# A change to a kernel

A Trainium2 kernel in raw Bass. Each change is traced through the code before it is run; then its result is given, and at the end why.

## The inputs

From the reference program:

~~~python
kernel_name = 'mk_adj_ffn_d1_adj_r2_f9a23a'
~~~

The reference program's inputs, by name, type and shape:

~~~text
x: float32 [64, 128, 128]
adj: int32 [128, 128]
L0_gnn_W: float32 [4, 128, 32]
L0_gnn_a: float32 [4, 64]
L0_ffn_Wr: float32 [128, 8]
L0_ffn_br: float32 [8]
L0_ffn_W1: float32 [8, 128, 256]
L0_ffn_b1: float32 [8, 256]
L0_ffn_W2: float32 [8, 256, 128]
L0_ffn_b2: float32 [8, 128]
L0_ffn_gamma: float32 [128]
L0_ffn_beta: float32 [128]
~~~

## The kernel

This version passes the check below. Parts that the changes do not touch are left out, as marked.

~~~python
from contextlib import ExitStack
import concourse.bass as bass
from concourse import mybir
F32 = mybir.dt.float32
BF16 = mybir.dt.bfloat16
U32 = mybir.dt.uint32
I32 = mybir.dt.int32
ALU = mybir.AluOpType
ACT = mybir.ActivationFunctionType
AX = mybir.AxisListType
P = 128
HEADS, HS = 4, 32
COLS = HS + 2
WHC = HEADS * COLS
PARTS = 3
GRP = 4
EPS = 1e-5
ALPHA = 0.2
MASK = -float(2 ** 53)
R_EI, R_HOT, R_EJ, R_MAX = 0, PARTS, PARTS + PARTS * HEADS, 2 * PARTS + PARTS * HEADS
def gat_moe_kernel(nc, x, adj, gat_w, gat_a, wr, br, w1, b1, w2, b2, gamma, beta,
                   ident_c, select_c, onehot_c, ej_dram, em_dram, id_dram, tw_dram, out):
    NB = x.shape[0]
    E, _, FF = w1.shape
    FC = FF // P
    GROUPS = NB // GRP
    HALF = NB // 2
    HCOLS = HALF * HEADS
    CAP = float(-(-NB * P * 5 // (4 * E)))
    SLOTW = FF + FC
    with ExitStack() as ctx:
        def sb(name, shape, dt=F32):
            return ctx.enter_context(nc.sbuf_tensor(name, shape, dt))
        def sem(name):
            return ctx.enter_context(nc.semaphore(name))
        X = sb("X", [P, NB * P])
        WH = sb("WH", [P, NB * WHC])
        ROWS = sb("ROWS", [P, NB * 512], BF16)
        LX = sb("LX", [P, NB * P], BF16)
        ident = sb("ident", [P, P])
        identb = sb("identb", [P, P], BF16)
        ident4 = sb("ident4", [P, 512], BF16)
        mask4 = sb("mask4", [P, 512], BF16)
        selects = sb("selects", [P, 3 * P], BF16)
        sel_ej, sel_max, sel_b2 = (selects[:, P * n:P * n + P] for n in range(3))
        wx = sb("wx", [P, WHC])
        stats = sb("stats", [P, 2, GRP * 6])
        mv = sb("mv", [P, 2, GRP * 2])
        rstd = sb("rstd", [P, 2, GRP])
        mv2 = sb("mv2", [P, NB * 2])
        rstd2 = sb("rstd2", [P, NB])
        neg_half = sb("neg_half", [P, GRP])
        slot_a = sb("slot_a", [P, 2, 512])
        slot_b = sb("slot_b", [P, 2, 512])
        mx = sb("mx", [P, NB * HEADS])
        parts = sb("parts", [P, 2 * PARTS, P], BF16)
# ... lines 57 to 66 left out
        zs = sb("zs", [P, 2, 512])
        zsum = sb("zsum", [P, NB])
        onehotf, selectf = lre[:, 0, :], lre[:, 1, 0:3 * P]
        abc, wa = dif[:, 0, 0:2 * P], dif[:, 1, 0:2 * P]
        onehot = prb[:, 0, 0:256].bitcast(BF16)
        adji, maskf = hexp[:, 0, 0:P].bitcast(I32), hexp[:, 1, 0:P]
        table_at = 0
        def table(words, rows=NB * 3 // 4):
# ... lines 75 to 93 left out
        ones = sb("ones", [P, P])
        ids = sb("ids", [1, 2 * NB], U32)
        wtok = sb("wtok", [P, 2 * NB])
        PS = ctx.enter_context(nc.psum_tensor("PS", [P, 8, 512], F32))
        ld_x = [sem("ld_x0"), sem("ld_x1")]
        ld_c, ld_adj, ld_w, ld_f = sem("ld_c"), sem("ld_adj"), sem("ld_w"), sem("ld_f")
        setup_done = sem("setup_done")
        zeroed, hot_cast, hot_laid = sem("zeroed"), sem("hot_cast"), sem("hot_laid")
        consts, chain, wx_ready, ones_set = sem("consts"), sem("chain"), sem("wx_ready"), sem("ones_set")
        b1_turned, b1_laid = sem("b1_turned"), sem("b1_laid")
        b2_parts, b2_zero, b2_laid = sem("b2_parts"), sem("b2_zero"), sem("b2_laid")
        a_stats, a_mv, a_rstd = sem("a_stats"), sem("a_mv"), sem("a_rstd")
        a_xn, a_xnT, a_xT, a_wh, a_kept = sem("a_xn"), sem("a_xnT"), sem("a_xT"), sem("a_wh"), sem("a_kept")
        s_parts, s_turned, s_kept = sem("s_parts"), sem("s_turned"), sem("s_kept")
        ej_out, ej_rows, em_out, em_rows = sem("ej_out"), sem("ej_rows"), sem("em_out"), sem("em_rows")
        t_ps, t_mx = sem("t_ps"), sem("t_mx")
        x_ps, x_mp, x_l, x_d, x_p, x_av = (sem(f"x_{n}") for n in ("ps", "mp", "l", "d", "p", "av"))
        x_rec, x_hn, x_hm, x_he, x_el, x_x1 = (sem(f"x_{n}") for n in ("rec", "hn", "hm", "he", "el", "x1"))
        x_st, x_mv, x_kmv, x_keep, x_rs, x_z, x_zt, x_ze, x_zm = (
            sem(f"x_{n}") for n in ("st", "mv", "kmv", "keep", "rs", "z", "zt", "ze", "zm"))
        r_mm, r_sub, r_exp, r_top, r_dram, r_load = (sem(f"r_{n}") for n in ("mm", "sub", "exp", "top", "dram", "load"))
        f_w, f_h, f_g, f_p, f_z, f_r1, f_r, f_st = (
            sem(f"f_{n}") for n in ("w", "h", "g", "p", "z", "r1", "r", "st"))
        f_mv, f_rs, f_y, f_xb, f_o = (sem(f"f_{n}") for n in ("mv", "rs", "y", "xb", "o"))
        stored = [sem("stored0"), sem("stored1")]
        ln_x = X[:, :]
        def wait(eng, s, n):
            if isinstance(n, int) and n <= 0:
                return
            eng.wait_ge(s, n)
        def wait_apart(eng, s, n):
            if not isinstance(n, int):
                eng.reg_alu(counts[eng], n - 1, 1, ALU.add)
                n = counts[eng]
                eng.wait_ge(setup_done, 1)
                eng.wait_ge(setup_done, 1)
            wait(eng, s, n)
        def groups(eng, step, lo, hi, peel, drain):
            for n in range(lo, lo + peel):
                step(n, n % 2)
            with eng.Fori((lo + peel) // 2, hi // 2) as i:
                for q in range(2):
                    step(i * 2 + q, q)
            for n in range(hi, hi + drain):
                step(n, n % 2)
        def due(n, lo=0, hi=GROUPS):
            return not isinstance(n, int) or lo <= n < hi
        def at(n, width, count=1):
            return bass.ds(n * width, width * count)
        def batches(tile, b, count=GRP):
            return tile[:, at(b, P, count)]
# ... lines 145 to 149 left out
        def y_of(q, k, j):
            return PS[:, 4 + 2 * q + k // 2, ((k % 2) * 2 + j) * P:((k % 2) * 2 + j + 1) * P]
        def hid(k):
            return prb[:, k, :] if k < 2 else hexp[:, k - 2, :]
# ... lines 154 to 157 left out
        block = ctx.enter_context(nc.Block())
        @block.sync
        def _(sp):
            for c in range(2):
                b = c * HALF
                sp.dma_start(ln_x[:, b * P:(b + HALF) * P].rearrange("p (b f) -> p b f", f=P),
                             x[b:b + HALF].rearrange("b p f -> p b f")).then_inc(ld_x[c], 16)
                if c == 0:
                    sp.dma_start(wx[:, :].rearrange("p (h c) -> p h c", c=COLS)[:, :, 0:HS],
                                 gat_w.rearrange("h f d -> f h d")).then_inc(ld_w, 16)
                    sp.dma_start(abc[:, :], gat_a.rearrange("h d -> (h d)").partition_broadcast(P)).then_inc(ld_w, 16)
                    sp.dma_start(ident[:, :], ident_c).then_inc(ld_c, 16)
                    sp.dma_start(selectf[:, :], select_c).then_inc(ld_c, 16)
                    sp.dma_start(onehotf[:, :], onehot_c).then_inc(ld_c, 16)
                    sp.dma_start(adji[:, :], adj).then_inc(ld_adj, 16)
            sp.wait_ge(hot_cast, 1)
            sp.wait_ge(zeroed, 2)
            hot = onehot[R_HOT:R_EJ, :].unsqueeze(1).to_broadcast([R_EJ - R_HOT, NB, 512])
            sp.dma_start(ROWS[R_HOT:R_EJ, :].rearrange("p (b c) -> p b c", c=512), hot).then_inc(hot_laid, 16)
            for c in range(2):
                rows = slice(c * HCOLS, (c + 1) * HCOLS)
                sp.wait_ge(s_kept, c + 1)
                sp.dma_start(ej_dram[:, rows, :].rearrange("p r t -> r p t"), partsT[:, 0:PARTS, :]).then_inc(ej_out, 16)
                sp.wait_ge(ej_out, 16 * (c + 1))
                sp.dma_start(ROWS[R_EJ:R_MAX, c * HALF * 512:(c + 1) * HALF * 512],
                             ej_dram[:, rows, :].rearrange("p r t -> p (r t)")).then_inc(ej_rows, 16)
                for p in range(PARTS):
                    r0 = R_HOT + HEADS * p
                    sp.dma_start(LX[r0:r0 + HEADS, c * HALF * P:(c + 1) * HALF * P].rearrange("h (b t) -> h b t", t=P),
                                 ej_dram[p, rows, :].rearrange("(b h) t -> h b t", h=HEADS)).then_inc(ej_rows, 16)
            for c in range(2):
                rows = slice(c * HCOLS, (c + 1) * HCOLS)
                cols = slice(c * HALF * 512, (c + 1) * HALF * 512)
# ... lines 191 to 193 left out
                for k, r0 in ((0, R_EI), (1, R_MAX)):
                    sp.dma_start(ROWS[r0:r0 + PARTS, cols],
                                 em_dram[PARTS * k:PARTS * k + PARTS, rows, :].rearrange("p r t -> p (r t)")
                                 ).then_inc(em_rows, 16)
            sp.wait_ge(x_mp, NB * 3 // 4)
            sp.dma_start(b2f[:, :], b2.rearrange("e d -> (e d)").partition_broadcast(1)).then_inc(ld_f, 16)
            sp.dma_start(b1rows[:, :], b1.rearrange("e (c p) -> (e c) p", p=P)).then_inc(ld_f, 16)
            sp.dma_start(wrt[:, :], wr).then_inc(ld_f, 16)
# ... lines 202 to 226 left out
        def _(pool):
            as3 = lambda v: v.rearrange("p (b f) -> p b f", f=P)
            def inverse_std(n, q, done):
                nc.gpsimd.tensor_scalar(rstd[:, q, :], mv[:, q, 1:2 * GRP:2], EPS, None, ALU.add).then_inc(done, 1)
                wait(pool, done, 2 * n + 1)
                nc.gpsimd.tensor_tensor(rstd[:, q, :], rstd[:, q, :], neg_half[:, :], ALU.pow).then_inc(done, 1)
            def normalise(n, dst, mean, inv, done):
                wide = lambda v: v.unsqueeze(2).to_broadcast([P, GRP, P])
                nc.gpsimd.tensor_tensor(as3(dst), as3(batches(X, n * GRP)), wide(mean), ALU.subtract).then_inc(done, 1)
                wait_apart(pool, done, 2 * n + 1)
                nc.gpsimd.tensor_tensor(as3(dst), as3(dst), wide(inv), ALU.mult).then_inc(done, 1)
            rows32 = ROWS[:, :].bitcast(U32)
            nc.gpsimd.memset(neg_half[:, :], -0.5).then_inc(setup_done, 1)
            pool.wait_ge(setup_done, 1)
            nc.gpsimd.memset(rows32[:, NB * 128:], 0).then_inc(zeroed, 1)
            def a_step(n, q):
                wait_apart(pool, a_mv, GRP * (n + 1))
                inverse_std(n, q, a_rstd)
                wait(pool, a_rstd, 2 * (n + 1))
                wait_apart(pool, a_xnT, n - 1)
                normalise(n, slot_a[:, q, :], mv[:, q, 0:2 * GRP:2], rstd[:, q, :], a_xn)
            groups(pool, a_step, 0, GROUPS, 2, 0)
            def x_step(n, q):
                if due(n - 2):
                    g = n - 2
                    wait_apart(pool, x_el, g + 1)
                    nc.gpsimd.tensor_tensor(batches(X, g * GRP), batches(X, g * GRP), elu[:, q, :],
                                            ALU.add).then_inc(x_x1, 1)
                    wait_apart(pool, x_mv, GRP * (g + 1))
                    inverse_std(g, q, x_rs)
                    wait(pool, x_rs, 2 * (g + 1))
                    wait_apart(pool, x_zt, g - 1)
                    normalise(g, zs[:, q, :], mv[:, q, 0:2 * GRP:2], rstd[:, q, :], x_z)
                    nc.gpsimd.tensor_copy(rstd2[:, at(g, GRP)], rstd[:, q, :]).then_inc(x_keep, 1)
# ... lines 261 to 277 left out
        def _(dve):
            linked = [0]
            def link(ins):
                linked[0] += 1
                ins.then_inc(chain, 1)
                dve.wait_ge(chain, linked[0])
            rows32 = ROWS[:, :].bitcast(U32)
            nc.vector.memset(LX[:, :].bitcast(U32), 0).then_inc(ones_set, 1)
            dve.wait_ge(ones_set, 1)
            nc.vector.memset(LX[0:PARTS, :], 1.0).then_inc(ones_set, 1)
            nc.vector.memset(rows32[:, 0:NB * 128], 0).then_inc(zeroed, 1)
            nc.vector.memset(ones[:, :], 1.0).then_inc(ones_set, 1)
            dve.wait_ge(ld_c, 48)
            nc.vector.tensor_copy(identb[:, :], ident[:, :]).then_inc(consts, 1)
            nc.vector.tensor_copy(ident4[:, :].rearrange("p (r c) -> p r c", c=P),
# ... lines 293 to 307 left out
            def group_stats(n, q, source, done, done_mv, read, used, uses):
                wait(dve, read, GRP * (n - 1))
                for k in range(GRP):
                    nc.vector.bn_stats(stats[:, q, 6 * k:6 * k + 6], source(k)).then_inc(done, 1)
                wait(dve, done, GRP * (n + 1))
                wait_apart(dve, used, uses)
                for k in range(GRP):
                    nc.vector.bn_aggr(mv[:, q, 2 * k:2 * k + 2], stats[:, q, 6 * k:6 * k + 6]).then_inc(done_mv, 1)
            def a_step(n, q):
                if isinstance(n, int) and n == 0:
                    dve.wait_ge(ld_x[0], 16)
                    dve.wait_ge(ld_x[1], 16)
                group_stats(n, q, lambda k: batches(X, n * GRP + k, 1), a_stats, a_mv, a_mv, a_xn, 2 * (n - 1))
            groups(dve, a_step, 0, GROUPS, 2, 0)
            def split(values, first):
                v3 = lambda v: v.rearrange("p (n o) -> p n o", o=1)
                link(nc.vector.tensor_copy(v3(parts[:, first, :]), values))
                link(nc.vector.tensor_tensor(v3(res1[:, :]), values, v3(parts[:, first, :]), ALU.subtract))
                link(nc.vector.tensor_copy(parts[:, first + 1, :], res1[:, :]))
                nc.vector.tensor_tensor(parts[:, first + 2, :], res1[:, :], parts[:, first + 1, :],
                                        ALU.subtract).then_inc(s_parts, 1)
            for c in range(2):
                dve.wait_ge(a_kept, GROUPS * (c + 1))
                if c:
                    dve.wait_ge(s_turned, c)
# ... lines 333 to 337 left out
                nc.vector.tensor_copy(partsT[:, 0:PARTS, :].rearrange("p a b -> p (a b)"),
                                      PS[:, 7, 0:PARTS * P // 2].bitcast(BF16)).then_inc(s_kept, 1)
                link(nc.vector.memset(ej, 1.0))
            def t_step(n, q):
                for k in range(GRP):
                    b = n * GRP + k
                    wait(dve, t_ps, b + 1)
                    nc.vector.tensor_reduce(mx[:, at(b, HEADS)], PS[:, k, :].rearrange("p (h j) -> p h j", j=P),
                                            AX.X, ALU.max).then_inc(t_mx, 1)
            groups(dve, t_step, 0, GROUPS, 2, 0)
            for c in range(2):
                dve.wait_ge(t_mx, NB)
                dve.wait_ge(s_turned, 2 + c)
                s3 = lambda v: v.rearrange("p (n o) -> p n o", o=1)
                mc = mx[:, c * HCOLS:(c + 1) * HCOLS]
# ... lines 353 to 355 left out
                link(nc.vector.scalar_tensor_tensor(lr, top, 1 / ALPHA, top, ALU.mult, ALU.max))
                link(nc.vector.scalar_tensor_tensor(rmax, mc, MASK / 2, lr, ALU.is_ge, ALU.mult))
                link(nc.vector.tensor_scalar(low, mc, MASK / 2, -MASK, ALU.is_lt, ALU.mult))
                link(nc.vector.tensor_tensor(s3(eir), s3(low), ei, ALU.add))
                split(s3(eir), 0)
                dve.wait_ge(s_parts, 2 + 2 * c + 1)
                split(s3(rmax), PARTS)
                dve.wait_ge(s_turned, 2 + c + 1)
                dve.wait_ge(ej_out if c == 0 else em_out, 32 if c == 0 else 16)
                nc.vector.tensor_copy(partsT[:, :, :].rearrange("p a b -> p (a b)"),
                                      PS[:, 7, 0:PARTS * P].bitcast(BF16)).then_inc(s_kept, 1)
            def pair(u, half, g, q):
                bank = 4 + half
                avp = PS[:, bank, 0:2 * HEADS * (HS + 1)].rearrange("p (n c) -> p n c", c=HS + 1)
                wait(dve, x_av, 2 * u + 2)
                if not isinstance(u, int) or u >= 2:
                    wait(dve, x_hn, u - 1)
                nc.vector.reciprocal(rec[:, half, :].rearrange("p (n o) -> p n o", o=1), avp[:, :, HS:HS + 1]).then_inc(x_rec, 1)
                wait(dve, x_rec, u + 1)
                if half == 0:
                    wait(dve, x_el, g - 1)
                nc.vector.tensor_tensor(
                    slot_a[:, q, half * 256:half * 256 + 256].rearrange("p (n d) -> p n d", d=HS), avp[:, :, 0:HS],
                    rec[:, half, :].unsqueeze(2).to_broadcast([P, 2 * HEADS, HS]), ALU.mult).then_inc(x_hn, 1)
            def x_step(n, q):
                for k in range(GRP):
                    b = n * GRP + k
                    if due(n):
                        wait(dve, x_l, b + 1)
                        wait(dve, x_mp, b + 1)
                        wait(dve, x_p, b - 1)
                        nc.vector.tensor_tensor(dif[:, k % 2, :], lre[:, k % 2, :], PS[:, 2 + k % 2, :],
                                                ALU.add).then_inc(x_d, 1)
                    if k == 0 and due(n - 1):
                        pair(2 * n - 2, 0, n - 1, 1 - q)
                    if k == 0 and due(n - 2):
                        g = n - 2
                        wait(dve, x_he, g + 1)
                        wait(dve, x_x1, g - 1)
                        nc.vector.scalar_tensor_tensor(elu[:, q, :], hexp[:, q, :], -1.0, slot_a[:, q, :],
                                                       ALU.add, ALU.max).then_inc(x_el, 1)
                    if k == 1 and due(n - 4):
                        g = n - 4
                        wait(dve, x_ze, g + 1)
                        zt = WH[:, at(g, GRP * WHC)].rearrange("p (b c) -> p b c", c=WHC)[:, :, 0:P]
                        nc.vector.tensor_reduce(zsum[:, at(g, GRP)], zt, AX.X, ALU.add).then_inc(x_zm, 1)
                    if k == 2 and due(n - 1):
                        pair(2 * n - 1, 1, n - 1, 1 - q)
                        wait(dve, x_hn, 2 * n)
                        wait(dve, x_he, n - 2)
                        nc.vector.tensor_scalar(slot_b[:, 1 - q, :], slot_a[:, 1 - q, :], 0.0, None,
                                                ALU.min).then_inc(x_hm, 1)
                    if k == 3 and due(n - 2):
                        g = n - 2
                        wait(dve, x_x1, g + 1)
                        group_stats(g, q, lambda j: batches(X, g * GRP + j, 1), x_st, x_mv, x_mv, x_keep, g - 1)
                        wait(dve, x_mv, GRP * (g + 1))
                        nc.vector.tensor_copy(mv2[:, at(g, 2 * GRP)], mv[:, q, :]).then_inc(x_kmv, 1)
# ... lines 414 to 498 left out
            groups(dve, f_step, 0, GROUPS, 4, 2)
        @block.scalar
        def _(act):
            nc.scalar.preload_act_table(ACT.Exp)
            def a_step(n, q):
                if due(n):
                    wait(act, a_xnT, n + 1)
                    wait(act, a_wh, n - 1)
                    nc.scalar.activation(slot_b[:, q, :], PS[:, q, :], ACT.Identity).then_inc(a_xT, 1)
                if due(n - 1):
                    g, r = n - 1, 1 - q
                    wait(act, a_wh, g + 1)
                    for j in range(2):
                        nc.scalar.activation(WH[:, at(g * 2 + j, 2 * WHC)], PS[:, 2 + 2 * r + j, 0:2 * WHC],
                                             ACT.Identity).then_inc(a_kept, 1)
            groups(act, a_step, 0, GROUPS, 2, 1)
            def x_step(n, q):
                for k in range(GRP):
                    b = n * GRP + k
                    if due(n):
                        wait(act, x_ps, b + 1)
                        wait(act, x_d, b - 1)
                        nc.scalar.activation(lre[:, k % 2, :], PS[:, k % 2, :], ACT.Relu,
                                             scale=1 / ALPHA - 1).then_inc(x_l, 1)
                    if not isinstance(b, int) or 1 <= b <= NB:
                        wait(act, x_d, b)
                        wait(act, x_av, b - 2)
                        nc.scalar.activation(prb[:, (k + 1) % 2, :], dif[:, (k + 1) % 2, :], ACT.Exp,
                                             scale=ALPHA).then_inc(x_p, 1)
                    if k == 3 and due(n - 1):
                        wait(act, x_hm, n)
                        wait(act, x_el, n - 2)
                        nc.scalar.activation(hexp[:, 1 - q, :], slot_b[:, 1 - q, :], ACT.Exp).then_inc(x_he, 1)
                    if k == 3 and due(n - 3):
                        g, r = n - 3, 1 - q
                        wait(act, x_zt, g + 1)
                        zt = WH[:, at(g, GRP * WHC)].rearrange("p (b c) -> p b c", c=WHC)[:, :, 0:P]
                        nc.scalar.activation(zt, PS[:, 6 + r, :].rearrange("p (b f) -> p b f", f=P),
                                             ACT.Identity).then_inc(x_ze, 1)
# ... lines 538 to 567 left out
        def _(pe):
            pe.wait_ge(ld_c, 48)
            pe.wait_ge(wx_ready, 2)
            def a_step(n, q):
                if due(n):
                    wait(pe, a_xn, 2 * (n + 1))
                    wait(pe, a_xT, n - 1)
                    for k in range(GRP):
                        last = nc.tensor.transpose(PS[:, q, k * P:k * P + P], slot_a[:, q, k * P:k * P + P], ident[:, :])
                    last.then_inc(a_xnT, 1)
                if due(n - 1):
                    g, r = n - 1, 1 - q
                    wait(pe, a_xT, g + 1)
                    wait(pe, a_kept, 2 * (g - 1))
                    for k in range(GRP):
                        last = nc.tensor.matmul(PS[:, 2 + 2 * r + k // 2, (k % 2) * WHC:(k % 2 + 1) * WHC],
                                                slot_b[:, r, k * P:k * P + P], wx[:, :], start=True, stop=True)
                    last.then_inc(a_wh, 1)
            groups(pe, a_step, 0, GROUPS, 2, 1)
            def turn(count):
                psb = PS[:, 7, :].bitcast(BF16)
                for p in range(count):
                    last = nc.tensor.transpose(psb[:, p * P:p * P + P], parts[:, p, :], identb[:, :])
                last.then_inc(s_turned, 1)
            pe.wait_ge(consts, 4)
            for c in range(2):
                pe.wait_ge(s_parts, c + 1)
                wait(pe, s_kept, c)
                turn(PARTS)
            pe.wait_ge(hot_laid, 16)
            pe.wait_ge(ej_rows, 16 * 8)
            def t_step(n, q):
                for k in range(GRP):
                    b = n * GRP + k
                    wait(pe, t_mx, b - 3)
                    if isinstance(b, int) and b < GRP:
                        pe.wait_ge(a_kept, 2 * GROUPS)
                    nc.tensor.matmul(PS[:, k, :], identb[:, :], mask4[:, :], start=True, stop=False)
                    nc.tensor.matmul(PS[:, k, :], sel_ej, ROWS[:, at(b, 512)], start=False, stop=True).then_inc(t_ps, 1)
            groups(pe, t_step, 0, GROUPS, 2, 0)
            for c in range(2):
                pe.wait_ge(s_parts, 2 + 2 * (c + 1))
                pe.wait_ge(s_kept, 2 + c)
                turn(2 * PARTS)
            pe.wait_ge(s_kept, 4)
            pe.wait_ge(em_rows, 16 * 4)
            pe.wait_ge(ones_set, 3)
            pe.wait_ge(t_mx, NB)
            def attend(b, k, half, bank):
                wait(pe, x_p, b + 1)
                for h in range(HEADS):
                    o = half * HEADS * (HS + 1) + h * (HS + 1)
                    v = WH[:, bass.ds(b * WHC + h * COLS, HS + 1)]
                    last = nc.tensor.matmul(PS[:, bank, o:o + HS + 1], prb[:, k % 2, h * P:h * P + P], v,
                                            start=True, stop=True)
                last.then_inc(x_av, 1)
            def x_step(n, q):
                for k in range(GRP):
                    b = n * GRP + k
                    if due(n):
                        wait(pe, x_l, b - 1)
                        nc.tensor.matmul(PS[:, k % 2, :], mask4[:, 0:P], ident4[:, :], start=True, stop=False)
                        nc.tensor.matmul(PS[:, k % 2, :], LX[:, at(b, P)], ROWS[:, at(b, 512)],
                                         start=False, stop=True).then_inc(x_ps, 1)
                        wait(pe, x_d, b - 1)
                        nc.tensor.matmul(PS[:, 2 + k % 2, :], mask4[:, 0:P], ident4[:, :], start=True, stop=False)
                        nc.tensor.matmul(PS[:, 2 + k % 2, :], LX[:, at(b, P)], ROWS[:, at(b, 512)], start=False, stop=False)
                        nc.tensor.matmul(PS[:, 2 + k % 2, :], sel_max, ROWS[:, at(b, 512)],
                                         start=False, stop=True).then_inc(x_mp, 1)
                    if not isinstance(b, int) or 2 <= b < NB + 2:
                        if k < 2:
                            if k == 0:
                                wait(pe, x_hn, 2 * n - 2)
                            attend(b - 2, k, k % 2, 5)
                        else:
                            if k == 2:
                                wait(pe, x_hn, 2 * n - 1)
                            attend(b - 2, k, k % 2, 4)
                if due(n - 3):
                    g, r = n - 3, 1 - q
                    wait(pe, x_z, 2 * (g + 1))
                    wait(pe, x_ze, g - 1)
                    for k in range(GRP):
                        last = nc.tensor.transpose(PS[:, 6 + r, k * P:k * P + P], zs[:, r, k * P:k * P + P], ident[:, :])
                    last.then_inc(x_zt, 1)
            groups(pe, x_step, 0, GROUPS, 4, 4)
            pe.wait_ge(x_d, NB)
            pe.wait_ge(ld_f, 16 * (7 + FC))
# ... lines 656 to 659 left out
            nc.tensor.matmul(PS[0:NB, 1, 0:E], ones[0:NB, 0:NB], rt[:, 2, :], start=True, stop=True).then_inc(r_mm, 1)
            pe.wait_ge(r_load, 32)
            pe.wait_ge(b2_laid, 16)
            def f_step(n, q):
                for k in range(GRP):
                    if due(n):
                        b = n * GRP + k
# ... lines 667 to 693 left out
def constants(heads, parts):
    import numpy as np
    select = np.zeros((P, 3 * P), np.float32)
    select[R_EJ:R_EJ + parts, 0:P] = 1
    select[R_MAX:R_MAX + parts, P:2 * P] = -1
    select[0:parts, 2 * P:3 * P] = 1
    onehot = np.zeros((P, heads * P), np.float32)
    for p in range(parts):
        for h in range(heads):
            onehot[R_HOT + heads * p + h, h * P:(h + 1) * P] = 1
    return {"c_ident": np.eye(P, dtype=np.float32), "c_select": select, "c_onehot": onehot}
_INS = ["x", "adj", "L0_gnn_W", "L0_gnn_a", "L0_ffn_Wr", "L0_ffn_br", "L0_ffn_W1", "L0_ffn_b1", "L0_ffn_W2",
        "L0_ffn_b2", "L0_ffn_gamma", "L0_ffn_beta"]
def kernel(**inputs):
# ... lines 708 to 713 left out
    for name in _INS:
        a = _np.ascontiguousarray(inputs[name])
        arrays[f"in_{name}"] = a
        args.append(nc.dram_tensor(f"in_{name}", a.shape, _mybir.dt.from_np(a.dtype), kind="ExternalInput").ap())
    for name, a in constants(HEADS, PARTS).items():
        arrays[name] = a
        args.append(nc.dram_tensor(name, a.shape, _mybir.dt.from_np(a.dtype), kind="ExternalInput").ap())
    nb = inputs["x"].shape[0]
    for name, shape, dt in (("ej_dram", (PARTS, nb * HEADS, P), BF16), ("em_dram", (2 * PARTS, nb * HEADS, P), BF16),
                            ("id_dram", (nb, 2), U32), ("tw_dram", (nb, 2), F32)):
        args.append(nc.dram_tensor(name, shape, dt, kind="Internal").ap())
    args.append(nc.dram_tensor("out_0", (nb, P, P), F32, kind="ExternalOutput").ap())
# ... lines 726 to 729 left out
~~~

## The check

Each version is built for the chip and then run in the instruction-level simulator with its race detector on. The run must end, and the outputs must be finite and agree with the reference within bounds. A version can fail by a data race, a semaphore race, a deadlock, NaN or inf, wrong values, a read of memory that it has not written, or a refusal by the build. The simulator fills memory that was never written with NaN and refuses most reads of bytes that still belong to an earlier tile.

## Change 1, to the kernel above

~~~diff
--- before.py
+++ after.py
@@ -17,7 +17,7 @@
 EPS = 1e-5
 ALPHA = 0.2
 MASK = -float(2 ** 53)
-R_EI, R_HOT, R_EJ, R_MAX = 0, PARTS, PARTS + PARTS * HEADS, 2 * PARTS + PARTS * HEADS
+R_EJ, R_EI, R_HOT, R_MAX = 0, PARTS, 2 * PARTS, 2 * PARTS + PARTS * HEADS
 def gat_moe_kernel(nc, x, adj, gat_w, gat_a, wr, br, w1, b1, w2, b2, gamma, beta,
                    ident_c, select_c, onehot_c, ej_dram, em_dram, id_dram, tw_dram, out):
     NB = x.shape[0]
@@ -25,9 +25,11 @@
     FC = FF // P
     GROUPS = NB // GRP
     HALF = NB // 2
+    HG = GROUPS // 2
     HCOLS = HALF * HEADS
     CAP = float(-(-NB * P * 5 // (4 * E)))
     SLOTW = FF + FC
+    X_LOADS = ((0, 2 * GRP), (2 * GRP, HALF), (HALF, NB))
     with ExitStack() as ctx:
         def sb(name, shape, dt=F32):
             return ctx.enter_context(nc.sbuf_tensor(name, shape, dt))
@@ -50,6 +52,7 @@
         mv2 = sb("mv2", [P, NB * 2])
         rstd2 = sb("rstd2", [P, NB])
         neg_half = sb("neg_half", [P, GRP])
+        zero = sb("zero", [P, 1])
         slot_a = sb("slot_a", [P, 2, 512])
         slot_b = sb("slot_b", [P, 2, 512])
         mx = sb("mx", [P, NB * HEADS])
@@ -95,15 +98,17 @@
         ids = sb("ids", [1, 2 * NB], U32)
         wtok = sb("wtok", [P, 2 * NB])
         PS = ctx.enter_context(nc.psum_tensor("PS", [P, 8, 512], F32))
-        ld_x = [sem("ld_x0"), sem("ld_x1")]
+        ld_x = [sem(f"ld_x{n}") for n in range(len(X_LOADS))]
         ld_c, ld_adj, ld_w, ld_f = sem("ld_c"), sem("ld_adj"), sem("ld_w"), sem("ld_f")
         setup_done = sem("setup_done")
         zeroed, hot_cast, hot_laid = sem("zeroed"), sem("hot_cast"), sem("hot_laid")
         consts, chain, wx_ready, ones_set = sem("consts"), sem("chain"), sem("wx_ready"), sem("ones_set")
+        lx_zeroed, zero_set = sem("lx_zeroed"), sem("zero_set")
         b1_turned, b1_laid = sem("b1_turned"), sem("b1_laid")
         b2_parts, b2_zero, b2_laid = sem("b2_parts"), sem("b2_zero"), sem("b2_laid")
         a_stats, a_mv, a_rstd = sem("a_stats"), sem("a_mv"), sem("a_rstd")
-        a_xn, a_xnT, a_xT, a_wh, a_kept = sem("a_xn"), sem("a_xnT"), sem("a_xT"), sem("a_wh"), sem("a_kept")
+        a_xn_v, a_xn_p = sem("a_xn_v"), sem("a_xn_p")
+        a_xnT, a_xT, a_wh, a_kept = sem("a_xnT"), sem("a_xT"), sem("a_wh"), sem("a_kept")
         s_parts, s_turned, s_kept = sem("s_parts"), sem("s_turned"), sem("s_kept")
         ej_out, ej_rows, em_out, em_rows = sem("ej_out"), sem("ej_rows"), sem("em_out"), sem("em_rows")
         t_ps, t_mx = sem("t_ps"), sem("t_mx")
@@ -116,7 +121,8 @@
             sem(f"f_{n}") for n in ("w", "h", "g", "p", "z", "r1", "r", "st"))
         f_mv, f_rs, f_y, f_xb, f_o = (sem(f"f_{n}") for n in ("mv", "rs", "y", "xb", "o"))
         stored = [sem("stored0"), sem("stored1")]
-        ln_x = X[:, :]
+        ZSUM = 2 * HEADS * (HS + 1)
+        VB = GRP // 2
         def wait(eng, s, n):
             if isinstance(n, int) and n <= 0:
                 return
@@ -128,9 +134,11 @@
                 eng.wait_ge(setup_done, 1)
                 eng.wait_ge(setup_done, 1)
             wait(eng, s, n)
-        def groups(eng, step, lo, hi, peel, drain):
+        def groups(eng, step, lo, hi, peel, drain, between=None):
             for n in range(lo, lo + peel):
                 step(n, n % 2)
+            if between:
+                between()
             with eng.Fori((lo + peel) // 2, hi // 2) as i:
                 for q in range(2):
                     step(i * 2 + q, q)
@@ -158,28 +166,22 @@
         block = ctx.enter_context(nc.Block())
         @block.sync
         def _(sp):
-            for c in range(2):
-                b = c * HALF
-                sp.dma_start(ln_x[:, b * P:(b + HALF) * P].rearrange("p (b f) -> p b f", f=P),
-                             x[b:b + HALF].rearrange("b p f -> p b f")).then_inc(ld_x[c], 16)
-                if c == 0:
-                    sp.dma_start(wx[:, :].rearrange("p (h c) -> p h c", c=COLS)[:, :, 0:HS],
-                                 gat_w.rearrange("h f d -> f h d")).then_inc(ld_w, 16)
-                    sp.dma_start(abc[:, :], gat_a.rearrange("h d -> (h d)").partition_broadcast(P)).then_inc(ld_w, 16)
-                    sp.dma_start(ident[:, :], ident_c).then_inc(ld_c, 16)
-                    sp.dma_start(selectf[:, :], select_c).then_inc(ld_c, 16)
-                    sp.dma_start(onehotf[:, :], onehot_c).then_inc(ld_c, 16)
-                    sp.dma_start(adji[:, :], adj).then_inc(ld_adj, 16)
+            for c, (b, e) in enumerate(X_LOADS):
+                sp.dma_start(X[:, b * P:e * P].rearrange("p (b f) -> p b f", f=P),
+                             x[b:e].rearrange("b p f -> p b f")).then_inc(ld_x[c], 16)
             sp.wait_ge(hot_cast, 1)
             sp.wait_ge(zeroed, 2)
-            hot = onehot[R_HOT:R_EJ, :].unsqueeze(1).to_broadcast([R_EJ - R_HOT, NB, 512])
-            sp.dma_start(ROWS[R_HOT:R_EJ, :].rearrange("p (b c) -> p b c", c=512), hot).then_inc(hot_laid, 16)
+            hot = onehot[R_HOT:R_MAX, :].unsqueeze(1).to_broadcast([R_MAX - R_HOT, NB, 512])
+            sp.dma_start(ROWS[R_HOT:R_MAX, :].rearrange("p (b c) -> p b c", c=512), hot).then_inc(hot_laid, 16)
+            sp.wait_ge(lx_zeroed, 1)
+            one = onehot[R_EI:R_HOT, 0:P].unsqueeze(1).to_broadcast([PARTS, NB, P])
+            sp.dma_start(LX[R_EI:R_HOT, :].rearrange("p (b c) -> p b c", c=P), one).then_inc(hot_laid, 16)
             for c in range(2):
                 rows = slice(c * HCOLS, (c + 1) * HCOLS)
                 sp.wait_ge(s_kept, c + 1)
                 sp.dma_start(ej_dram[:, rows, :].rearrange("p r t -> r p t"), partsT[:, 0:PARTS, :]).then_inc(ej_out, 16)
                 sp.wait_ge(ej_out, 16 * (c + 1))
-                sp.dma_start(ROWS[R_EJ:R_MAX, c * HALF * 512:(c + 1) * HALF * 512],
+                sp.dma_start(ROWS[R_EJ:R_EI, c * HALF * 512:(c + 1) * HALF * 512],
                              ej_dram[:, rows, :].rearrange("p r t -> p (r t)")).then_inc(ej_rows, 16)
                 for p in range(PARTS):
                     r0 = R_HOT + HEADS * p
@@ -230,21 +232,24 @@
                 nc.gpsimd.tensor_scalar(rstd[:, q, :], mv[:, q, 1:2 * GRP:2], EPS, None, ALU.add).then_inc(done, 1)
                 wait(pool, done, 2 * n + 1)
                 nc.gpsimd.tensor_tensor(rstd[:, q, :], rstd[:, q, :], neg_half[:, :], ALU.pow).then_inc(done, 1)
-            def normalise(n, dst, mean, inv, done):
-                wide = lambda v: v.unsqueeze(2).to_broadcast([P, GRP, P])
-                nc.gpsimd.tensor_tensor(as3(dst), as3(batches(X, n * GRP)), wide(mean), ALU.subtract).then_inc(done, 1)
+            def normalise(n, dst, mean, inv, done, first=0):
+                wide = lambda v: v.unsqueeze(2).to_broadcast([P, GRP - first, P])
+                nc.gpsimd.tensor_tensor(as3(dst), as3(batches(X, n * GRP + first, GRP - first)), wide(mean),
+                                        ALU.subtract).then_inc(done, 1)
                 wait_apart(pool, done, 2 * n + 1)
                 nc.gpsimd.tensor_tensor(as3(dst), as3(dst), wide(inv), ALU.mult).then_inc(done, 1)
             rows32 = ROWS[:, :].bitcast(U32)
             nc.gpsimd.memset(neg_half[:, :], -0.5).then_inc(setup_done, 1)
+            nc.gpsimd.memset(zero[:, :], 0.0).then_inc(zero_set, 1)
             pool.wait_ge(setup_done, 1)
             nc.gpsimd.memset(rows32[:, NB * 128:], 0).then_inc(zeroed, 1)
             def a_step(n, q):
+                wait(pool, a_xn_v, VB * (n - 1))
                 wait_apart(pool, a_mv, GRP * (n + 1))
                 inverse_std(n, q, a_rstd)
                 wait(pool, a_rstd, 2 * (n + 1))
                 wait_apart(pool, a_xnT, n - 1)
-                normalise(n, slot_a[:, q, :], mv[:, q, 0:2 * GRP:2], rstd[:, q, :], a_xn)
+                normalise(n, slot_a[:, q, VB * P:], mv[:, q, 2 * VB:2 * GRP:2], rstd[:, q, VB:], a_xn_p, VB)
             groups(pool, a_step, 0, GROUPS, 2, 0)
             def x_step(n, q):
                 if due(n - 2):
@@ -281,11 +286,7 @@
                 linked[0] += 1
                 ins.then_inc(chain, 1)
                 dve.wait_ge(chain, linked[0])
-            rows32 = ROWS[:, :].bitcast(U32)
-            nc.vector.memset(LX[:, :].bitcast(U32), 0).then_inc(ones_set, 1)
-            dve.wait_ge(ones_set, 1)
-            nc.vector.memset(LX[0:PARTS, :], 1.0).then_inc(ones_set, 1)
-            nc.vector.memset(rows32[:, 0:NB * 128], 0).then_inc(zeroed, 1)
+            nc.vector.memset(LX[:, :].bitcast(U32), 0).then_inc(lx_zeroed, 1)
             nc.vector.memset(ones[:, :], 1.0).then_inc(ones_set, 1)
             dve.wait_ge(ld_c, 48)
             nc.vector.tensor_copy(identb[:, :], ident[:, :]).then_inc(consts, 1)
@@ -314,11 +315,18 @@
                 for k in range(GRP):
                     nc.vector.bn_aggr(mv[:, q, 2 * k:2 * k + 2], stats[:, q, 6 * k:6 * k + 6]).then_inc(done_mv, 1)
             def a_step(n, q):
-                if isinstance(n, int) and n == 0:
-                    dve.wait_ge(ld_x[0], 16)
-                    dve.wait_ge(ld_x[1], 16)
-                group_stats(n, q, lambda k: batches(X, n * GRP + k, 1), a_stats, a_mv, a_mv, a_xn, 2 * (n - 1))
-            groups(dve, a_step, 0, GROUPS, 2, 0)
+                for c, (b, _) in enumerate(X_LOADS):
+                    if isinstance(n, int) and n * GRP == b:
+                        dve.wait_ge(ld_x[c], 16)
+                if due(n):
+                    group_stats(n, q, lambda k: batches(X, n * GRP + k, 1), a_stats, a_mv, a_mv, a_xn_p, 2 * (n - 1))
+                if due(n - 1):
+                    wait(dve, a_xnT, n - 2)
+                    wait_apart(dve, a_rstd, 2 * n)
+                    for k in range(VB):
+                        nc.vector.tensor_scalar(slot_a[:, 1 - q, k * P:k * P + P], batches(X, (n - 1) * GRP + k, 1),
+                                                mv[:, 1 - q, 2 * k:2 * k + 1], rstd[:, 1 - q, k:k + 1], ALU.subtract,
+                                                ALU.mult).then_inc(a_xn_v, 1)
             def split(values, first):
                 v3 = lambda v: v.rearrange("p (n o) -> p n o", o=1)
                 link(nc.vector.tensor_copy(v3(parts[:, first, :]), values))
@@ -326,7 +334,7 @@
                 link(nc.vector.tensor_copy(parts[:, first + 1, :], res1[:, :]))
                 nc.vector.tensor_tensor(parts[:, first + 2, :], res1[:, :], parts[:, first + 1, :],
                                         ALU.subtract).then_inc(s_parts, 1)
-            for c in range(2):
+            def ej_parts(c):
                 dve.wait_ge(a_kept, GROUPS * (c + 1))
                 if c:
                     dve.wait_ge(s_turned, c)
@@ -338,15 +346,17 @@
                 nc.vector.tensor_copy(partsT[:, 0:PARTS, :].rearrange("p a b -> p (a b)"),
                                       PS[:, 7, 0:PARTS * P // 2].bitcast(BF16)).then_inc(s_kept, 1)
                 link(nc.vector.memset(ej, 1.0))
+            groups(dve, a_step, 0, HG, 4, 0)
+            groups(dve, a_step, HG, GROUPS, 4, 1, between=lambda: ej_parts(0))
+            ej_parts(1)
             def t_step(n, q):
                 for k in range(GRP):
                     b = n * GRP + k
                     wait(dve, t_ps, b + 1)
                     nc.vector.tensor_reduce(mx[:, at(b, HEADS)], PS[:, k, :].rearrange("p (h j) -> p h j", j=P),
                                             AX.X, ALU.max).then_inc(t_mx, 1)
-            groups(dve, t_step, 0, GROUPS, 2, 0)
-            for c in range(2):
-                dve.wait_ge(t_mx, NB)
+            def em_parts(c):
+                dve.wait_ge(t_mx, HALF * (c + 1))
                 dve.wait_ge(s_turned, 2 + c)
                 s3 = lambda v: v.rearrange("p (n o) -> p n o", o=1)
                 mc = mx[:, c * HCOLS:(c + 1) * HCOLS]
@@ -356,18 +366,29 @@
                 link(nc.vector.scalar_tensor_tensor(lr, top, 1 / ALPHA, top, ALU.mult, ALU.max))
                 link(nc.vector.scalar_tensor_tensor(rmax, mc, MASK / 2, lr, ALU.is_ge, ALU.mult))
                 link(nc.vector.tensor_scalar(low, mc, MASK / 2, -MASK, ALU.is_lt, ALU.mult))
+                link(nc.vector.scalar_tensor_tensor(rmax, low, 1 / ALPHA - 1, rmax, ALU.mult, ALU.add))
                 link(nc.vector.tensor_tensor(s3(eir), s3(low), ei, ALU.add))
                 split(s3(eir), 0)
                 dve.wait_ge(s_parts, 2 + 2 * c + 1)
                 split(s3(rmax), PARTS)
+            def em_keep(c):
                 dve.wait_ge(s_turned, 2 + c + 1)
                 dve.wait_ge(ej_out if c == 0 else em_out, 32 if c == 0 else 16)
                 nc.vector.tensor_copy(partsT[:, :, :].rearrange("p a b -> p (a b)"),
                                       PS[:, 7, 0:PARTS * P].bitcast(BF16)).then_inc(s_kept, 1)
+            groups(dve, t_step, 0, HG, 2, 0)
+            em_parts(0)
+            groups(dve, t_step, HG, GROUPS, 2, 0, between=lambda: em_keep(0))
+            em_parts(1)
+            em_keep(1)
+            def keep_sums(g):
+                nc.vector.tensor_copy(zsum[:, at(g, GRP)], PS[:, 4, ZSUM:ZSUM + GRP]).then_inc(x_zm, 1)
             def pair(u, half, g, q):
                 bank = 4 + half
                 avp = PS[:, bank, 0:2 * HEADS * (HS + 1)].rearrange("p (n c) -> p n c", c=HS + 1)
                 wait(dve, x_av, 2 * u + 2)
+                if half == 0 and due(g - 3):
+                    keep_sums(g - 3)
                 if not isinstance(u, int) or u >= 2:
                     wait(dve, x_hn, u - 1)
                 nc.vector.reciprocal(rec[:, half, :].rearrange("p (n o) -> p n o", o=1), avp[:, :, HS:HS + 1]).then_inc(x_rec, 1)
@@ -386,19 +407,18 @@
                         wait(dve, x_p, b - 1)
                         nc.vector.tensor_tensor(dif[:, k % 2, :], lre[:, k % 2, :], PS[:, 2 + k % 2, :],
                                                 ALU.add).then_inc(x_d, 1)
+                    if k == 0 and due(n - 4):
+                        wait(dve, x_zt, n - 3)
                     if k == 0 and due(n - 1):
                         pair(2 * n - 2, 0, n - 1, 1 - q)
+                    elif k == 0 and due(n - 4):
+                        keep_sums(n - 4)
                     if k == 0 and due(n - 2):
                         g = n - 2
                         wait(dve, x_he, g + 1)
                         wait(dve, x_x1, g - 1)
                         nc.vector.scalar_tensor_tensor(elu[:, q, :], hexp[:, q, :], -1.0, slot_a[:, q, :],
                                                        ALU.add, ALU.max).then_inc(x_el, 1)
-                    if k == 1 and due(n - 4):
-                        g = n - 4
-                        wait(dve, x_ze, g + 1)
-                        zt = WH[:, at(g, GRP * WHC)].rearrange("p (b c) -> p b c", c=WHC)[:, :, 0:P]
-                        nc.vector.tensor_reduce(zsum[:, at(g, GRP)], zt, AX.X, ALU.add).then_inc(x_zm, 1)
                     if k == 2 and due(n - 1):
                         pair(2 * n - 1, 1, n - 1, 1 - q)
                         wait(dve, x_hn, 2 * n)
@@ -499,7 +519,17 @@
             groups(dve, f_step, 0, GROUPS, 4, 2)
         @block.scalar
         def _(act):
+            act.dma_start(adji[:, :], adj).then_inc(ld_adj, 16)
+            act.dma_start(ident[:, :], ident_c).then_inc(ld_c, 16)
+            act.dma_start(wx[:, :].rearrange("p (h c) -> p h c", c=COLS)[:, :, 0:HS],
+                          gat_w.rearrange("h f d -> f h d")).then_inc(ld_w, 16)
+            act.dma_start(abc[:, :], gat_a.rearrange("h d -> (h d)").partition_broadcast(P)).then_inc(ld_w, 16)
+            act.dma_start(selectf[:, :], select_c).then_inc(ld_c, 16)
+            act.dma_start(onehotf[:, :], onehot_c).then_inc(ld_c, 16)
             nc.scalar.preload_act_table(ACT.Exp)
+            act.wait_ge(zero_set, 1)
+            nc.scalar.activation(ROWS[:, 0:NB * 256].bitcast(F32), zero[:, :].to_broadcast([P, NB * 128]),
+                                 ACT.Identity).then_inc(zeroed, 1)
             def a_step(n, q):
                 if due(n):
                     wait(act, a_xnT, n + 1)
@@ -570,7 +600,8 @@
             pe.wait_ge(wx_ready, 2)
             def a_step(n, q):
                 if due(n):
-                    wait(pe, a_xn, 2 * (n + 1))
+                    wait(pe, a_xn_v, VB * (n + 1))
+                    wait(pe, a_xn_p, 2 * (n + 1))
                     wait(pe, a_xT, n - 1)
                     for k in range(GRP):
                         last = nc.tensor.transpose(PS[:, q, k * P:k * P + P], slot_a[:, q, k * P:k * P + P], ident[:, :])
@@ -583,35 +614,35 @@
                         last = nc.tensor.matmul(PS[:, 2 + 2 * r + k // 2, (k % 2) * WHC:(k % 2 + 1) * WHC],
                                                 slot_b[:, r, k * P:k * P + P], wx[:, :], start=True, stop=True)
                     last.then_inc(a_wh, 1)
-            groups(pe, a_step, 0, GROUPS, 2, 1)
-            def turn(count):
+            def turn(count, parts_due, kept_due):
+                pe.wait_ge(s_parts, parts_due)
+                wait(pe, s_kept, kept_due)
                 psb = PS[:, 7, :].bitcast(BF16)
                 for p in range(count):
                     last = nc.tensor.transpose(psb[:, p * P:p * P + P], parts[:, p, :], identb[:, :])
                 last.then_inc(s_turned, 1)
+            groups(pe, a_step, 0, HG, 2, 0)
             pe.wait_ge(consts, 4)
-            for c in range(2):
-                pe.wait_ge(s_parts, c + 1)
-                wait(pe, s_kept, c)
-                turn(PARTS)
-            pe.wait_ge(hot_laid, 16)
-            pe.wait_ge(ej_rows, 16 * 8)
+            groups(pe, a_step, HG, GROUPS, 4, 1, between=lambda: turn(PARTS, 1, 0))
+            turn(PARTS, 2, 1)
             def t_step(n, q):
+                if isinstance(n, int) and n == 0:
+                    pe.wait_ge(a_kept, 2 * GROUPS)
+                if isinstance(n, int) and n % HG == 0:
+                    pe.wait_ge(ej_rows, 16 * 4 * (n // HG + 1))
                 for k in range(GRP):
                     b = n * GRP + k
                     wait(pe, t_mx, b - 3)
-                    if isinstance(b, int) and b < GRP:
-                        pe.wait_ge(a_kept, 2 * GROUPS)
                     nc.tensor.matmul(PS[:, k, :], identb[:, :], mask4[:, :], start=True, stop=False)
-                    nc.tensor.matmul(PS[:, k, :], sel_ej, ROWS[:, at(b, 512)], start=False, stop=True).then_inc(t_ps, 1)
-            groups(pe, t_step, 0, GROUPS, 2, 0)
-            for c in range(2):
-                pe.wait_ge(s_parts, 2 + 2 * (c + 1))
-                pe.wait_ge(s_kept, 2 + c)
-                turn(2 * PARTS)
+                    nc.tensor.matmul(PS[:, k, :], sel_ej[0:PARTS, :], ROWS[0:PARTS, at(b, 512)],
+                                     start=False, stop=True).then_inc(t_ps, 1)
+            groups(pe, t_step, 0, HG, 2, 0)
+            groups(pe, t_step, HG, GROUPS, 2, 0, between=lambda: turn(2 * PARTS, 4, 2))
+            turn(2 * PARTS, 6, 3)
             pe.wait_ge(s_kept, 4)
-            pe.wait_ge(em_rows, 16 * 4)
-            pe.wait_ge(ones_set, 3)
+            pe.wait_ge(em_rows, 16 * 2)
+            pe.wait_ge(hot_laid, 32)
+            pe.wait_ge(ones_set, 1)
             pe.wait_ge(t_mx, NB)
             def attend(b, k, half, bank):
                 wait(pe, x_p, b + 1)
@@ -621,35 +652,39 @@
                     last = nc.tensor.matmul(PS[:, bank, o:o + HS + 1], prb[:, k % 2, h * P:h * P + P], v,
                                             start=True, stop=True)
                 last.then_inc(x_av, 1)
+            def turn_z(g, r):
+                wait(pe, x_z, 2 * (g + 1))
+                wait(pe, x_ze, g - 1)
+                wait(pe, x_zm, g)
+                for k in range(GRP):
+                    nc.tensor.matmul(PS[:, 4, ZSUM + k:ZSUM + k + 1], zs[:, r, k * P:k * P + P], ones[:, 0:1],
+                                     start=True, stop=True)
+                for k in range(GRP):
+                    last = nc.tensor.transpose(PS[:, 6 + r, k * P:k * P + P], zs[:, r, k * P:k * P + P], ident[:, :])
+                last.then_inc(x_zt, 1)
             def x_step(n, q):
+                if isinstance(n, int) and n == 3:
+                    pe.wait_ge(em_rows, 16 * 4)
                 for k in range(GRP):
                     b = n * GRP + k
                     if due(n):
                         wait(pe, x_l, b - 1)
-                        nc.tensor.matmul(PS[:, k % 2, :], mask4[:, 0:P], ident4[:, :], start=True, stop=False)
                         nc.tensor.matmul(PS[:, k % 2, :], LX[:, at(b, P)], ROWS[:, at(b, 512)],
-                                         start=False, stop=True).then_inc(x_ps, 1)
+                                         start=True, stop=True).then_inc(x_ps, 1)
                         wait(pe, x_d, b - 1)
                         nc.tensor.matmul(PS[:, 2 + k % 2, :], mask4[:, 0:P], ident4[:, :], start=True, stop=False)
                         nc.tensor.matmul(PS[:, 2 + k % 2, :], LX[:, at(b, P)], ROWS[:, at(b, 512)], start=False, stop=False)
                         nc.tensor.matmul(PS[:, 2 + k % 2, :], sel_max, ROWS[:, at(b, 512)],
                                          start=False, stop=True).then_inc(x_mp, 1)
                     if not isinstance(b, int) or 2 <= b < NB + 2:
-                        if k < 2:
-                            if k == 0:
-                                wait(pe, x_hn, 2 * n - 2)
-                            attend(b - 2, k, k % 2, 5)
-                        else:
-                            if k == 2:
-                                wait(pe, x_hn, 2 * n - 1)
-                            attend(b - 2, k, k % 2, 4)
-                if due(n - 3):
-                    g, r = n - 3, 1 - q
-                    wait(pe, x_z, 2 * (g + 1))
-                    wait(pe, x_ze, g - 1)
-                    for k in range(GRP):
-                        last = nc.tensor.transpose(PS[:, 6 + r, k * P:k * P + P], zs[:, r, k * P:k * P + P], ident[:, :])
-                    last.then_inc(x_zt, 1)
+                        if k == 0:
+                            wait(pe, x_hn, 2 * n - 2)
+                        if k == 2:
+                            wait(pe, x_hn, 2 * n - 1)
+                    if k == 2 and due(n - 3):
+                        turn_z(n - 3, 1 - q)
+                    if not isinstance(b, int) or 2 <= b < NB + 2:
+                        attend(b - 2, k, k % 2, 5 if k < 2 else 4)
             groups(pe, x_step, 0, GROUPS, 4, 4)
             pe.wait_ge(x_d, NB)
             pe.wait_ge(ld_f, 16 * (7 + FC))
@@ -660,6 +695,7 @@
             nc.tensor.matmul(PS[0:NB, 1, 0:E], ones[0:NB, 0:NB], rt[:, 2, :], start=True, stop=True).then_inc(r_mm, 1)
             pe.wait_ge(r_load, 32)
             pe.wait_ge(b2_laid, 16)
+            pe.wait_ge(x_ze, GROUPS)
             def f_step(n, q):
                 for k in range(GRP):
                     if due(n):
@@ -698,6 +734,7 @@
     select[R_MAX:R_MAX + parts, P:2 * P] = -1
     select[0:parts, 2 * P:3 * P] = 1
     onehot = np.zeros((P, heads * P), np.float32)
+    onehot[R_EI:R_EI + parts] = 1
     for p in range(parts):
         for h in range(heads):
             onehot[R_HOT + heads * p + h, h * P:(h + 1) * P] = 1
~~~

### Trace

1. Hunks, in order.
- The row map becomes R_EJ=0, R_EI=3, R_HOT=6, R_MAX=18.
- `HG`, `X_LOADS`, `zero`, three `ld_x` semaphores, `lx_zeroed` and `zero_set` appear; `a_xn` splits into `a_xn_v` and `a_xn_p`; `ZSUM` and `VB`=2 are new.
- `groups` gains `between`, called after the peeled steps and before the loop.
- SP loads X in three pieces; the other loads move to ACT. LX's one-rows now come by DMA from `onehot`, on `hot_laid`.
- Pool normalises batches 2 and 3 of a group; DVE does batches 0 and 1, one step late.
- DVE sets LX to zero; ACT zeroes the first half of ROWS.
- DVE's `ej_parts`, `em_parts` and `em_keep` are interleaved with the steps; PE's `turn` likewise.
- `rmax` takes one more term and the first score matmul loses the mask.
- Row sums of z move to PE, bank 4 columns from `ZSUM`=264, copied by `keep_sums`.
- `constants` sets onehot rows 3..5 to one.

2. Row map. Is every row in the right place? `select[R_EJ:R_EJ+parts, 0:P]` gives rows 0..2, and `t_step` uses `sel_ej[0:PARTS, :]` with `ROWS[0:PARTS, ...]`. The ej DMA goes to `ROWS[R_EJ:R_EI]`, 3 rows. The hot DMA covers rows 6..17, twelve rows. LX rows 3..5 are ones against ei in ROWS rows 3..5; LX rows 0..2 and 18..20 stay zero. The map agrees.

3. Zeroing. SP waits `zeroed` 2: Pool's memset of `rows32[:, NB * 128:]` gives one, and ACT's write of `ROWS[:, 0:NB * 256].bitcast(F32)` the other. The halves are disjoint and cover ROWS. ACT waits `zero_set` before reading `zero`. LX ones wait `lx_zeroed`. PE waits `hot_laid` 32 before `x_step`, so `prb`, which holds `onehot`, is rewritten only later by way of `x_d`.

4. The dropped mask. Could an unmasked score leak? `dif` adds bank 2+k%2, which still has the mask, so a masked entry stays near -2^53. For a row masked throughout, `low` is 2^53; the first bank then holds about 2^53 and Relu gives 4·2^53. The new line `rmax = low * (1 / ALPHA - 1) + rmax` subtracts that same 4·2^53. The terms cancel to a uniform row.

5. The split normalisation, slots. DVE at step n writes `slot_a[:, 1 - q]` batches 0, 1 of group n-1 after `wait(dve, a_xnT, n - 2)`, which covers group n-3, the slot's former user. Pool rewrites `rstd[:, q]` for group n after `wait(pool, a_xn_v, VB * (n - 1))`, that is after DVE used group n-2. `wait_apart(dve, a_rstd, 2 * n)` covers both Pool instructions of groups 0..n-1. The slots hold.

6. Does the lag fit the new interleaving? Lines on DVE:
`groups(dve, a_step, 0, HG, 4, 0)`
`groups(dve, a_step, HG, GROUPS, 4, 1, between=lambda: ej_parts(0))`.
On PE:
`groups(pe, a_step, 0, HG, 2, 0)`
`groups(pe, a_step, HG, GROUPS, 4, 1, between=lambda: turn(PARTS, 1, 0))`.
Take HG=8 as an example. DVE's peel runs steps 8, 9, 10, 11. Step n increments `a_xn_v` twice, for group n-1. After step 11, groups 0..10 are done: 22. Then DVE enters `ej_parts(0)`.

7. PE's peel also runs steps 8..11 before `turn`. Step 8 needs `a_xn_v` 18, step 9 needs 20, step 10 needs 22: all reached. Step 11 executes `wait(pe, a_xn_v, VB * (n + 1))`, which is 24. Only DVE step 12 brings 24, and that is in the loop after `ej_parts(0)`.

8. Does `ej_parts(0)` need PE to go past step 11? Its first wait is `a_kept` 16 (GROUPS with GROUPS=16), meaning groups 0..7; PE issues the group 7 matmul in step 8 and ACT keeps it, so this is met. It later copies `PS[:, 7, 0:PARTS * P // 2].bitcast(BF16)` into `partsT`. Bank 7 is filled by `turn`, whose only signal is `last.then_inc(s_turned, 1)`. Part of the body between is left out, but that copy reads the transposes of the parts `split` has just made, and in the passing kernel it can be ordered after them only through `s_turned`. PE's `turn(PARTS, 1, 0)` comes after its step 11.

9. So the cycle is: DVE waits for `s_turned` 1, behind PE's `a_xn_v` 24; PE waits for `a_xn_v` 24, behind DVE's `ej_parts(0)`. Could another engine supply the two increments? `a_xn_v` is incremented only in DVE's `a_step`; Pool increments `a_xn_p`. With Pool, `a_xn_p` for group 11 needs `a_mv` 48, given by DVE step 11, so Pool is not the obstacle. Each engine's queue is in order; TensorE only pulls weight loads ahead, by the Trainium skill's tensor engine page, and a semaphore wait is not skipped by that.

10. Is the result tied to HG=8? For general HG, DVE has 2·(HG+3) after its peel and PE wants 2·(HG+4) in its last peeled step. The shortfall is 2 for any larger HG as well. PE's peel equal to DVE's, with DVE one group behind, is the cause.

11. The second interleaving, for comparison. DVE runs `t_step` HG and HG+1, then `em_keep(0)`; PE runs the same two, then `turn(2 * PARTS, 4, 2)`. `t_step` on DVE has no lag: `t_mx` for these blocks comes before `em_keep(0)`, and `s_parts` 4 comes from `em_parts(0)` before that. This pairing ends cleanly.

12. Row sums on PE. `turn_z` waits `x_zm` g and writes bank 4, while DVE reads that bank in `pair` half 0; `wait(pe, x_hn, 2 * n - 1)` at k == 2 precedes it. `keep_sums` follows `x_zt`. Nothing earlier than step 6's point is met there, since this stage comes after.

13. Earlier faults? The three X pieces have their own semaphores, and the peeled n = 0, 2 and HG are integers where `n * GRP == b`. The moved loads keep their counts (`ld_c` 48). The pointer scalars `mv` and `rstd` share fp32. No race or refusal shows before the stall.

14. Weighing: the row map, mask algebra and slots hold. The stall at PE step HG+3 depends on no timing. Its only unseen link is the `s_turned` wait before a copy of PE's output, which the data flow demands. The forecast is a deadlock between DVE and PE in the first stage.

Verdict before the run: it deadlocks (chance of passing: 4 in 100).

### Result

The version deadlocked.

~~~text
DeadlockException: Deadlock detected!
simulate(): machine quiescent with 8 timeline(s) still parked — deadlock:
  Core 0: PE waits for DVE, DVE waits for PE.
  The program has branches, so an instruction said to be still to come may never run.
  Core 0: PE is stuck at I-3535 (EventSemaphore, just before kernel.py:607): a_xn_v (Sem125) is 22 and must be >= 24. DVE I-931 (TensorScalarPtr, kernel.py:327) would add 1, but comes 24 instructions after I-852, where DVE is stuck; 5 more instructions would add to it.
  Core 0: DVE is stuck at I-852 (TensorCopy, kernel.py:346): s_turned (Sem132) is 0 and must be >= 1. PE I-3549 (Matmult, kernel.py:622) would add 1, but comes 12 instructions after I-3535, where PE is stuck; 3 more instructions would add to it.
  Core 0: PL is stuck at I-184 (TensorScalarPtr, kernel.py:232): a_mv (Sem123) is 48 and must be >= 52. DVE I-916 (BNStatsAggregate, kernel.py:316) would add 1, but comes 16 instructions after I-852, where DVE is stuck; 7 more instructions would add to it.
  Core 0: ACT is stuck at I-2241 (EventSemaphore, just before kernel.py:537): a_xnT (Sem127) is 11 and must be >= 12. PE I-3539 (Matmult, kernel.py:607) would add 1, but comes 4 instructions after I-3535, where PE is stuck; 2 more instructions would add to it.
  Core 0: SP is stuck at I-61 (DMACopy, kernel.py:182): s_kept (Sem133) is 0 and must be >= 1. DVE I-852 (TensorCopy, kernel.py:346) would add 1, but DVE is stuck at it; 3 more instructions would add to it.
~~~

## Trying a fix

Steps 6 to 10 found it: a_xn_v is 22 of 24 at PE I-3535, s_turned 0 of 1 at DVE I-852. PE must peel two steps before `turn`, keeping DVE's interleaving. Also unordered: `ej_rows` and `em_rows` second-half increments, and PE's bank 4 writes in drain step GROUPS.

~~~diff
--- before.py
+++ after.py
@@ -182,4 +182,5 @@
                 sp.dma_start(ej_dram[:, rows, :].rearrange("p r t -> r p t"), partsT[:, 0:PARTS, :]).then_inc(ej_out, 16)
                 sp.wait_ge(ej_out, 16 * (c + 1))
+                wait(sp, ej_rows, 16 * 4 * c)
                 sp.dma_start(ROWS[R_EJ:R_EI, c * HALF * 512:(c + 1) * HALF * 512],
                              ej_dram[:, rows, :].rearrange("p r t -> p (r t)")).then_inc(ej_rows, 16)
@@ -194,4 +195,5 @@
                 sp.dma_start(em_dram[:, rows, :].rearrange("p r t -> r p t"), partsT[:, :, :]).then_inc(em_out, 16)
                 sp.wait_ge(em_out, 16 * (c + 1))
+                wait(sp, em_rows, 16 * 2 * c)
                 for k, r0 in ((0, R_EI), (1, R_MAX)):
                     sp.dma_start(ROWS[r0:r0 + PARTS, cols],
@@ -624,5 +626,5 @@
             groups(pe, a_step, 0, HG, 2, 0)
             pe.wait_ge(consts, 4)
-            groups(pe, a_step, HG, GROUPS, 4, 1, between=lambda: turn(PARTS, 1, 0))
+            groups(pe, a_step, HG, GROUPS, 2, 1, between=lambda: turn(PARTS, 1, 0))
             turn(PARTS, 2, 1)
             def t_step(n, q):
@@ -677,5 +679,5 @@
                         nc.tensor.matmul(PS[:, 2 + k % 2, :], sel_max, ROWS[:, at(b, 512)],
                                          start=False, stop=True).then_inc(x_mp, 1)
-                    if not isinstance(b, int) or 2 <= b < NB + 2:
+                    if not isinstance(b, int) or 2 <= b <= NB + 2:
                         if k == 0:
                             wait(pe, x_hn, 2 * n - 2)
~~~

PE steps 8 and 9 need at most 20 of the 22 increments, and step 8 still issues group 7 for `a_kept` 16, so `turn` runs. SP's waits for 64 and 32 order later DMA increments behind those PE counts. At b = NB+2 PE waits for x_hn 2*GROUPS-1, which DVE reaches without that write. The main risk is another fault in left-out lines or in the later stages, which never ran. Chance of passing: 82 in 100.

The patched version passed the check.

The run confirms that `turn` with two peeled steps breaks the cycle and that the version completes; it was not run on a chip. No run tested the two SP waits or the `NB + 2` bound alone, so none is proven. With the patch, half 1's loads start only once half 0's have landed.

## Why change 1 failed

Each engine reaches its waits in program order, as the code and the message show. The original ran every `a_step` on both engines before any ej parts, so no exchange stood between peeled steps. By the Trainium skill's debugging page, unsatisfiable semaphore waits hang a kernel, so a chip would hang too (not run).

The row loads have another rule. Nothing orders DMAs across engines, so an increment is safe only when it comes after the wait, or after the increments which that wait counted. The original's PE waited once for each full total, 128 on `ej_rows` and 64 on `em_rows`; the change waits for halves.

For bank 4, the Trainium skill's PSUM page says that a TensorE write and a VectorE read of one bank and quadrant at the same time collide even at disjoint columns. The original kept the z sums out of that bank.

The trace in hindsight. The forecast was right. Steps 6 to 9 decided it. Step 8 rested partly on left-out lines of `ej_parts`; the message confirms its `s_turned` wait.

Step 12 is false in the drain: "`wait(pe, x_hn, 2 * n - 1)` at k == 2 precedes it". That wait sits under `2 <= b < NB + 2`. With NB = 64, n = 16 and k = 2, b is 66, so it is skipped, and `turn_z` may write bank 4 while DVE's `pair` reads it. The patched version widens the bound to `b <= NB + 2`, so the wait, for 31, is made there.

The trace also missed that PE's wait for `ej_rows` 64 can be filled partly by half 1's DMAs, and its wait for `em_rows` 32 likewise. The patched version makes SP wait for half 0's count before it issues half 1's loads. All of these lie after the stall, and no run shows them as failures.

To carry over. When an exchange between two engines is inserted among their steps, count on both sides what each semaphore has reached and what each wait needs before the exchange, with any lag of one engine behind the other. Check guarded waits again at the drain steps. Where one wait for a DMA total becomes waits for parts of it, check what orders the later increments.
